# A change to a kernel

A Trainium2 kernel in Tile for eight cores. Each change is traced through the code before it is run; then its result is given, and at the end why.

## The inputs

From the reference program:

~~~python
kernel_name = 'mk_conv_preact_d2_conv_nhwc512_r4_dd1042'
_drawn_inputs = setup_float32
def setup_float32(seed: int=0):
    np.random.seed(seed)
    _w = jnp.asarray
    def _rec_inputs():
        import jax
        import jax.numpy as jnp
        _gk = jax.random.key(0)
        x = -0.0002091 + 1 * jax.random.normal(jax.random.fold_in(_gk, 1), (16, 28, 28, 128), jnp.float32)
        return x
    x = _rec_inputs()
    def _L0_conv_setup():
        import jax, jax.numpy as jnp
        import numpy as np
        from jax import lax
        NUM_GROUPS = 32
        key = jax.random.key(0)
        kx, kw = jax.random.split(key)
        B, H, Wd, Cin = (16, 28, 28, 128)
        filters = 128
        x = jax.random.normal(kx, (B, H, Wd, Cin), dtype=jnp.float32)
        W = jax.random.normal(kw, (3, 3, Cin // NUM_GROUPS, filters), dtype=jnp.float32) * 0.05
        return {'x': x, 'W': W}
    _L0_conv_all = _L0_conv_setup()
    _L0_conv_in = {k: v for k, v in _L0_conv_all.items() if k in ('W',)}
    del _L0_conv_all
    def _L1_conv_setup():
        import jax, jax.numpy as jnp
        import numpy as np
        DIM = 128
        HEADS = 16
        HEAD_DIM = DIM // HEADS
        K = 7
        R = (K - 1) // 2
        SCALE = HEAD_DIM ** (-0.5)
        key = jax.random.key(0)
        k0, k1, k2, k3 = jax.random.split(key, 4)
        x = jax.random.normal(k0, (8, 56, 56, DIM), jnp.float32)
        w_qkv = jax.random.normal(k1, (DIM, 3 * DIM), jnp.float32) * 0.02
        b_qkv = jnp.zeros((3 * DIM,), jnp.float32)
        rpb = jax.random.normal(k2, (HEADS, 2 * K - 1, 2 * K - 1), jnp.float32) * 0.02
        w_proj = jax.random.normal(k3, (DIM, DIM), jnp.float32) * 0.02
        b_proj = jnp.zeros((DIM,), jnp.float32)
        return {'x': x, 'w_qkv': w_qkv, 'b_qkv': b_qkv, 'rpb': rpb, 'w_proj': w_proj, 'b_proj': b_proj}
    _L1_conv_all = _L1_conv_setup()
    _L1_conv_in = {k: v for k, v in _L1_conv_all.items() if k in ('w_qkv', 'b_qkv', 'rpb', 'w_proj', 'b_proj')}
    del _L1_conv_all
    return {'x': x, 'L0_conv_W': _L0_conv_in['W'], 'L1_conv_w_qkv': _L1_conv_in['w_qkv'], 'L1_conv_b_qkv': _L1_conv_in['b_qkv'], 'L1_conv_rpb': _L1_conv_in['rpb'], 'L1_conv_w_proj': _L1_conv_in['w_proj'], 'L1_conv_b_proj': _L1_conv_in['b_proj']}
def setup_float32(seed=0):
    import zlib
    import numpy as np
    out = dict(_drawn_inputs(seed))
    spreads = {'L1_conv_b_qkv': (0.0, 0.416), 'L1_conv_b_proj': (0.0, 0.1)}
    factors = {'L1_conv_w_qkv': 8.0, 'L1_conv_rpb': 8.0, 'L1_conv_w_proj': 2.697}
    for name, (base, spread) in spreads.items():
        noise = np.random.default_rng([zlib.crc32(name.encode()), seed]).standard_normal(out[name].shape)
        drawn = base * np.exp(spread * noise) if base else spread * noise
        out[name] = jnp.asarray(drawn.astype(out[name].dtype))
    for name, factor in factors.items():
        out[name] = (out[name] * factor).astype(out[name].dtype)
    return out
def setup_inputs():
    return {k: jnp.asarray(v).astype(jnp.bfloat16) for k, v in setup_float32(0).items()}
~~~

## The kernel

This version passes the check below.

~~~python
import numpy as np
import ml_dtypes
import concourse.bass as bass
import concourse.tile as tile
from concourse import mybir
from concourse.libnrt import (
    TRN2_NUM_CORES_PER_NODE,
    PhysicalAddress,
    get_dma_mask_from_physical,
    logical_to_physical_core_id,
)
BF = mybir.dt.bfloat16
F32 = mybir.dt.float32
ACT = mybir.ActivationFunctionType
OP = mybir.AluOpType
SCALE = 8.0 ** -0.5
IOFF = 44
IW = 200
NK = 121
BANDS = [(0, 8, 0, 0), (8, 4, 5, 1), (12, 4, 9, 1), (16, 4, 13, 1), (20, 8, 17, 2)]
NQ = [8, 4, 8]
SLOTS = [
    [(0, 0)],
    [(0, 1), (0, 2)],
    [(0, 4)],
    [(0, 3), (1, 0)],
    [(1, 1), (1, 2), (1, 3), (2, 1)],
    [(1, 4), (2, 0)],
    [(2, 4), (3, 0)],
    [(2, 2), (2, 3), (3, 1), (3, 2)],
    [(3, 4), (4, 1)],
    [(4, 0)],
    [(4, 2), (4, 3)],
    [(4, 4)],
    [(3, 3)],
]
BLOCKS = [(0, 8), (8, 13)]
PIECES = [(0, 448), (448, 336)]
def input_shard_spec():
    return {"x": (("core_a", "core_b", "hbm"), None, None, None)}
def _start(t, q):
    return max(0, q - 3) if t == 0 else (q if t == 1 else min(q, 4))
def _shift(t, q):
    return 6 - q if t == 0 else 3 - q
def _consts():
    c = np.zeros((128, 0), np.float32)
    where = {}
    def put(name, a):
        nonlocal c
        full = np.zeros((128, a.shape[1]), np.float32)
        full[: a.shape[0]] = a
        where[name] = (c.shape[1], a.shape[1])
        c = np.concatenate([c, full], axis=1)
    p = np.arange(128)
    put("ident", np.eye(128))
    put("blk", (p[:, None] // 4 == p[None, :] // 4).astype(np.float32))
    put("rep", (np.arange(4)[:, None] == p[None, :] % 4).astype(np.float32))
    ts = np.zeros((117, 11, 99))
    for sh in range(-4, 7):
        for m in range(99):
            b = m % 11 + sh
            if 0 <= b < 13:
                ts[m // 11 * 13 + b, sh + 4, m] = 1
    put("ts", ts.reshape(117, 1089))
    cm = np.zeros((99, 20))
    kc = np.arange(99) % 11
    off = 0
    for t in range(3):
        for q in range(NQ[t]):
            s = _start(t, q)
            cm[:, off] = (kc >= s) & (kc < s + 7)
            off += 1
    put("cm", cm)
    for lo in range(7):
        base = 0 if lo < 3 else (2 if lo < 5 else 4)
        m = np.zeros((99, IW))
        for r in range(99):
            dh = r // 11 + base
            if lo <= dh <= lo + 6:
                m[r, r + IOFF] = 1
        put(f"i{lo}", m)
    put("qm", ((p[:, None] // 8) % 8 == np.arange(8)[None, :]).astype(np.float32))
    for q in (64, 32, 16):
        put(f"mk{q}", (np.arange(16)[None, :] % (128 // q) == p[:, None] // q).astype(np.float32))
        put(f"is{q}", (p[:, None] % q == np.arange(q)[None, :]).astype(np.float32))
    return c.astype(ml_dtypes.bfloat16), where
def kernel(tc, ins, outs):
    nc = tc.nc
    x, W = ins["x"], ins["L0_conv_W"]
    wqkv, bqkv = ins["L1_conv_w_qkv"], ins["L1_conv_b_qkv"]
    rpb, wproj, bproj = ins["L1_conv_rpb"], ins["L1_conv_w_proj"], ins["L1_conv_b_proj"]
    out = outs[0]
    carr, where = _consts()
    cdram = nc.inline_tensor(carr, name="ctab")
    gdram = nc.inline_tensor(
        (np.equal.outer(np.arange(128) // 4, np.arange(128) // 4) * 0.25).astype(np.float32), name="gtab"
    )
    with (
        tc.tile_pool(name="const", bufs=1) as cp,
        tc.tile_pool(name="work", bufs=2) as wp,
        tc.tile_pool(name="pp", bufs=6) as pp,
        tc.tile_pool(name="psS", bufs=2, space=bass.MemoryType.PSUM) as psS,
        tc.tile_pool(name="psO", bufs=2, space=bass.MemoryType.PSUM) as psO,
        tc.tile_pool(name="psW", bufs=2, space=bass.MemoryType.PSUM) as psW,
    ):
        land = cp.tile([112, 8, 14 * 128], BF, name="land")
        res = cp.tile([112, 14 * 128], BF, name="res")
        nconst = carr.shape[1]
        ct = cp.tile([128, nconst], BF, name="ct")
        def C(name, rows=128):
            o, n = where[name]
            return ct[0:rows, o : o + n]
        e1, e2, e3 = where["ts"][0], where["i0"][0], where["qm"][0]
        xt = []
        for i in range(2):
            xt.append(cp.tile([112, 7, 128], BF, name=f"xt{i}"))
        rp = cp.tile([16, 169], BF, name="rp")
        gm = cp.tile([128, 128], F32, name="gm")
        w4 = cp.tile([4, 9, 128], BF, name="w4")
        wq = cp.tile([128, 384], BF, name="wq")
        wpj = cp.tile([128, 128], BF, name="wpj")
        bq = cp.tile([128, 3], BF, name="bq")
        bp = cp.tile([128, 1], BF, name="bp")
        def ldx(i):
            nc.sync.dma_start(
                out=xt[i][:], in_=x[i].rearrange("h w c -> (h w) c").rearrange("(p k) c -> p k c", k=7)
            )
        nc.scalar.dma_start(out=ct[:, 0:e1], in_=cdram[:, 0:e1])
        ldx(0)
        nc.scalar.dma_start(out=w4[:], in_=W.rearrange("a b i o -> i (a b) o"))
        nc.sync.dma_start(out=gm[:], in_=gdram[:, :])
        nc.gpsimd.dma_start(out=rp[:], in_=rpb.rearrange("n a b -> n (a b)"))
        ldx(1)
        nc.scalar.dma_start(out=ct[:, e1:e2], in_=cdram[:, e1:e2])
        nc.sync.dma_start(out=wq[:], in_=wqkv[:, :])
        nc.sync.dma_start(out=ct[:, e2:e3], in_=cdram[:, e2:e3])
        nc.sync.dma_start(out=bq[:], in_=bqkv.rearrange("(a p) -> p a", p=128))
        nc.sync.dma_start(out=ct[:, e3:], in_=cdram[:, e3:])
        nc.sync.dma_start(out=wpj[:], in_=wproj[:, :])
        nc.sync.dma_start(out=bp[:], in_=bproj.rearrange("(p a) -> p a", a=1))
        xnp, vm = [], []
        for i in range(2):
            xnp.append(cp.tile([128, 30, 30], BF, name=f"xnp{i}"))
            vm.append([cp.tile([128, 5, 8, 17], BF, name=f"vm{i}{r}") for r in range(5)])
        mhalf = cp.tile([128, 1], F32, name="mhalf")
        warm = cp.tile([128, 512], BF, name="warm")
        nc.vector.memset(warm[:], 0)
        nc.gpsimd.memset(mhalf[:], -0.5)
        def zero_xnp(i):
            nc.gpsimd.memset(xnp[i][:].rearrange("p a b -> p (a b)").bitcast(mybir.dt.uint32), 0)
        def fill_pads(i):
            for r in range(5):
                nc.gpsimd.memset(vm[i][r][:, :, :, 16:17], 1.0)
            nc.gpsimd.memset(kT[i][:, :, 308:316], 0)
            nc.gpsimd.memset(xs[i][:, :, 308:316], 0)
        def heat(n):
            pz = psS.tile([128, 2, 512], F32, name="pz", tag="S")
            for u in range(n):
                nc.tensor.matmul(pz[:, u % 2, :], warm[:, 0:128], warm[:], start=True, stop=True)
        wd = cp.tile([128, 9, 128], BF, name="wd")
        pwt = []
        def wd_spread():
            pw = psS.tile([128, 2, 512], F32, name="pw", tag="S")
            pwt.extend([pw[:, 0, 0:384], pw[:, 1, 0:384]])
            pw = psO.tile([128, 384], F32, name="pw2", tag="O")
            pwt.append(pw[:])
            for a in range(3):
                nc.tensor.matmul(pwt[a], C("rep", 4), w4[:, 3 * a : 3 * a + 3, :], start=True, stop=True)
        def wd_mask(a):
            src, eng = pwt[a].rearrange("p (t c) -> p t c", c=128), nc.vector
            if a == 2:
                ws = wp.tile([128, 3, 128], BF, name="ws")
                nc.scalar.copy(ws[:], src)
                src, eng = ws[:], nc.gpsimd
            eng.tensor_tensor(
                wd[:, 3 * a : 3 * a + 3, :], src, C("blk").unsqueeze(1).broadcast_to([128, 3, 128]), OP.mult
            )
        bqs = cp.tile([128, 3], F32, name="bqs")
        def make_bq():
            nc.vector.tensor_scalar(bqs[:, 0:1], bq[:, 0:1], SCALE, None, OP.mult)
            nc.vector.tensor_copy(bqs[:, 1:3], bq[:, 1:3])
        tT = []
        coff = [0, 8 * 16, 12 * 16]
        qoff = [0, 8, 12]
        rT = cp.tile([128, 48], BF, name="rT")
        te = cp.tile([128, 11, 3, 16], BF, name="te")
        def make_rT():
            pt = psO.tile([128, 3, 16], BF, name="rtp", tag="O")
            for k, b in enumerate((0, 2, 4)):
                nc.tensor.transpose(pt[0:117, k, :], rp[:, 13 * b : 13 * b + 117], C("ident", 16)[:, 0:16])
            nc.scalar.copy(rT[0:117, :], pt[0:117].rearrange("p k n -> p (k n)"))
        def shift_T():
            pt = psS.tile([128, 2, 512], F32, name="ttp", tag="S")
            for u in range(11):
                s = 99 * (10 - u)
                nc.tensor.matmul(
                    pt[0:99, u // 6, 48 * (u % 6) : 48 * (u % 6) + 48],
                    C("ts", 117)[:, s : s + 99],
                    rT[0:117, :],
                    start=True,
                    stop=True,
                )
            for h, n in ((0, 6), (1, 5)):
                nc.scalar.activation(
                    te[0:99, 6 * h : 6 * h + n].rearrange("p u k n -> p (u k n)"), pt[0:99, h, 0 : 48 * n], ACT.Exp
                )
        def mask_T():
            tt = cp.tile([128, 3, 320], BF, name="tT")
            for t in range(3):
                nq = NQ[t]
                u0 = 0 if t == 0 else 3
                for k in range(3):
                    nc.vector.tensor_tensor(
                        tt[0:99, k, coff[t] : coff[t] + 16 * nq].rearrange("p (n q) -> p n q", q=nq),
                        te[0:99, u0 : u0 + nq, k, :].rearrange("p u n -> p n u"),
                        C("cm", 99)[:, qoff[t] : qoff[t] + nq].unsqueeze(1).broadcast_to([99, 16, nq]),
                        OP.mult,
                    )
            tT.extend(tt[:, k] for k in range(3))
        ET = {}
        def build_E(rt, t):
            nr, nq = NQ[rt], NQ[t]
            q = nr * nq
            w = 64 * nq
            ps = psS.tile([128, 2, 512], F32, name="es", tag="S")
            for r in range(nr):
                dsh = _shift(rt, r)
                lo = _start(rt, r) + dsh
                k = 0 if lo < 3 else (1 if lo < 5 else 2)
                s = IOFF + 11 * (dsh - 2 * k)
                l = C(f"i{lo}", 99)[:, s : s + 128]
                o = ps[:, r // 4, 0:w].rearrange("p (h q) -> p h q", q=4 * nq)[
                    :, :, r % 4 * nq : r % 4 * nq + nq
                ]
                nc.tensor.matmul(o, l, tT[k][0:99, coff[t] : coff[t] + 16 * nq], start=True, stop=True)
            e = cp.tile([128, 16, q], BF, name=f"E{rt}{t}")
            nc.scalar.copy(
                e[0:NK].rearrange("p h (a q) -> p a h q", q=4 * nq),
                ps[0:NK, 0 : nr // 4, 0:w].rearrange("p a (h q) -> p a h q", q=4 * nq),
            )
            ET[rt, t] = e
        gst = {}
        def stats(key, parts):
            st = wp.tile([128, 2, 6], F32, name="st")
            for h in range(2):
                nc.vector.bn_stats(st[:, h, :], parts[h])
            gst[key] = st
        def moments(key):
            st = gst[key]
            mv = wp.tile([128, 2], F32, name="mv")
            nc.vector.bn_aggr(mv[:], st[:].rearrange("p a b -> p (a b)"))
            nc.vector.scalar_tensor_tensor(mv[:, 1:2], mv[:, 0:1], mv[:, 0:1], mv[:, 1:2], OP.mult, OP.add)
            gst[key] = mv
        def group(key, pool=psW, tag="w"):
            pg = pool.tile([128, 2], F32, name="pg", tag=tag)
            nc.tensor.matmul(pg[:], gm[:], gst[key][:], start=True, stop=True)
            gst[key] = pg
        def invstd(key):
            pg = gst[key]
            gs = wp.tile([128, 2], F32, name="gs")
            nc.vector.tensor_copy(gs[:], pg[:])
            sq = wp.tile([128, 1], F32, name="sq")
            nc.vector.tensor_tensor(sq[:], gs[:, 0:1], gs[:, 0:1], OP.mult)
            ve = wp.tile([128, 1], F32, name="ve")
            nc.vector.scalar_tensor_tensor(ve[:], gs[:, 1:2], 1e-5, sq[:], OP.add, OP.subtract)
            rs = wp.tile([128, 1], F32, name="rs")
            nc.gpsimd.tensor_tensor(rs[:], ve[:], mhalf[:], OP.pow)
            gst[key] = (gs, rs)
        xb = [cp.tile([128, 784], BF, name=f"xb{i}") for i in range(2)]
        xT, x1, kT, qb, at, xs, wn = [], [], [], [], [], [], []
        for i in range(2):
            xT.append(cp.tile([128, 784], BF, name=f"xT{i}"))
            x1.append(cp.tile([128, 784], BF, name=f"x1{i}"))
            kT.append(cp.tile([128, 5, 316], BF, name=f"kT{i}"))
            xs.append(cp.tile([128, 5, 316], BF, name=f"xs{i}"))
            qb.append(cp.tile([128, 8, 28, 28], BF, name=f"qb{i}"))
            at.append(cp.tile([128, 28, 28], BF, name=f"at{i}"))
            wn.append(cp.tile([128, 384], BF, name=f"wn{i}"))
        ptt = {}
        def load_T(i):
            pt = psW.tile([128, 7, 112], BF, name="xtp", tag="w")
            for k in range(7):
                nc.tensor.transpose(pt[:, k, :], xt[i][:, k, :], C("ident", 112)[:, 0:112])
            ptt[i] = pt
        def stats1(i):
            flat = ptt[i][:].rearrange("c k p -> c (k p)")
            stats((0, i), [flat[:, 0:392], flat[:, 392:784]])
            nc.scalar.copy(xT[i][:].rearrange("c (p k) -> c k p", k=7), ptt[i][:])
        def norm1(i):
            gs, rs = gst[0, i]
            nc.vector.tensor_scalar(
                xnp[i][:, 1:29, 1:29],
                xT[i][:].rearrange("c (h w) -> c h w", w=28),
                gs[:, 0:1],
                rs[:],
                OP.subtract,
                OP.mult,
            )
        pct = {}
        def conv(i, h, hook=None):
            pool, tag = (psW, "w") if i == 0 else (psO, "O")
            pc = pool.tile([128, 14, 28], F32, name="pc", tag=tag)
            pct[i, h] = pc
            for t in range(9):
                if t == 5 and hook:
                    hook()
                kh, kw = divmod(t, 3)
                nc.tensor.matmul(
                    pc[:],
                    wd[:, t, :],
                    xnp[i][:, 14 * h + kh : 14 * h + kh + 14, kw : kw + 28],
                    start=(t == 0),
                    stop=(t == 8),
                )
        def resid1(i, h):
            sl = slice(392 * h, 392 * h + 392)
            nc.vector.tensor_tensor(x1[i][:, sl], pct[i, h][:].rearrange("c a b -> c (a b)"), xT[i][:, sl], OP.add)
            if h == 0:
                gst[1, i] = wp.tile([128, 2, 6], F32, name="st")
            nc.vector.bn_stats(gst[1, i][:, h, :], x1[i][:, sl])
        def strips(i, eng, cols=range(5)):
            v = x1[i][:].rearrange("c (h w) -> c h w", w=28)
            for c in cols:
                eng.tensor_copy(xs[i][:, c, 0:308].rearrange("c (a b) -> c a b", b=11), v[:, :, BANDS[c][2] : BANDS[c][2] + 11])
        bqf = [cp.tile([128, 1], F32, name=f"bqf{i}") for i in range(2)]
        mh = [cp.tile([128, 2], BF, name=f"mh{i}") for i in range(2)]
        def wscale(i):
            gs, rs = gst[1, i]
            nc.vector.tensor_scalar(wn[i][:], wq[:], rs[:], None, OP.mult)
            nc.vector.tensor_copy(mh[i][:, 0:1], gs[:, 0:1])
            nc.vector.tensor_tensor(mh[i][:, 1:2], gs[:, 0:1], mh[i][:, 0:1], OP.subtract)
        def qbias(i):
            pb = psW.tile([128, 2], F32, name="pb", tag="w")
            for a, c in ((0, 0), (1, 256)):
                for u in range(2):
                    nc.tensor.matmul(
                        pb[:, a : a + 1], wn[i][:, c : c + 128], mh[i][:, u : u + 1], start=(u == 0), stop=(u == 1)
                    )
            nc.vector.scalar_tensor_tensor(bqf[i][:], pb[:, 0:1], -SCALE, bqs[:, 0:1], OP.mult, OP.add)
            bv = wp.tile([128, 1], BF, name="bv")
            nc.vector.tensor_tensor(bv[:], bqs[:, 2:3], pb[:, 1:2], OP.subtract)
            gst["bv", i] = bv
        def make_bcol(i):
            pb = psW.tile([128, 1], F32, name="pbr", tag="w")
            nc.tensor.matmul(pb[:], wpj[:], gst["bv", i][:], start=True, stop=True)
            bc = wp.tile([128, 1], F32, name="bc")
            nc.vector.tensor_tensor(bc[:], pb[:], bp[:], OP.add)
            nc.scalar.activation(xb[i][:], x1[i][:], ACT.Identity, bias=bc[:])
        def kproj(i, cols=range(5), dve=False):
            for c in cols:
                pk = psW.tile([128, 308], F32, name="pk", tag="w")
                nc.tensor.matmul(
                    pk[:], wn[i][:, 128:256], xs[i][:, c, 0:308], start=True, stop=True
                )
                (nc.vector.tensor_copy if dve else nc.scalar.copy)(kT[i][:, c, 0:308], pk[:])
        qTt = {}
        def qproj(i, h):
            if h == 0:
                qTt[i] = wp.tile([128, 784], BF, name="qT")
            pq = psW.tile([128, 392], F32, name="pq", tag="w")
            sl = slice(392 * h, 392 * h + 392)
            nc.tensor.matmul(pq[:], wn[i][:, 0:128], x1[i][:, sl], start=True, stop=True)
            nc.scalar.activation(qTt[i][:, sl], pq[:], ACT.Identity, bias=bqf[i][:], scale=SCALE)
        def qexpand(i, r0, r1, ns=range(8)):
            sl = slice(28 * r0, 28 * r1)
            for n in ns:
                nc.vector.tensor_scalar(
                    qb[i][:, n].rearrange("c a b -> c (a b)")[:, sl],
                    qTt[i][:, sl],
                    C("qm")[:, n : n + 1],
                    None,
                    OP.mult,
                )
        def vproj(i, r, dve=False):
            kr = BANDS[r][2]
            for cs in ((0, 1, 2), (3, 4)):
                n = len(cs)
                pv = psW.tile([128, 4, 128], F32, name="pv", tag="w")
                for u, c in enumerate(cs):
                    nc.tensor.matmul(
                        pv[:, u, :],
                        xs[i][:, c, 11 * kr : 11 * kr + 128],
                        wn[i][:, 256:384],
                        start=True,
                        stop=True,
                    )
                dst = vm[i][r][0:NK, cs[0] : cs[0] + n, :, 0:16]
                src = pv[0:NK, 0:n, :].rearrange("p t (a d) -> p t a d", d=16)
                (nc.vector.tensor_copy if dve else nc.scalar.copy)(dst, src)
        live = {}
        def tiles_of(si):
            off, res_ = 0, []
            for r, c in SLOTS[si]:
                q = BANDS[r][1] * BANDS[c][1]
                res_.append((r, c, off, q))
                off += q
            return res_, off
        def scores(i, si):
            S = psS.tile([128, 2, 512], F32, name="S", tag="S")
            P = pp.tile([128, 1024], BF, name="P")
            info, width = tiles_of(si)
            n = len(info)
            for r, c, off, q in info:
                q0, nr, kr, _ = BANDS[r]
                c0, ncl, _, _ = BANDS[c]
                for hh in range(2):
                    pr = slice(64 * hh, 64 * hh + 64)
                    nc.tensor.matmul(
                        S[:, hh, 8 * off : 8 * off + 8 * q].rearrange("p (h a b) -> p h a b", h=8, b=ncl),
                        kT[i][pr, c, 11 * kr : 11 * kr + 128],
                        qb[i][pr, :, q0 : q0 + nr, c0 : c0 + ncl],
                        start=True,
                        stop=True,
                        tile_position=(64 * hh, 0),
                    )
            nc.scalar.activation(
                P[0:NK, 0 : 16 * width].rearrange("p (t a x) -> p t a x", t=n, a=2),
                S[0:NK, :, 0 : 8 * width].rearrange("p a (t x) -> p t a x", t=n),
                ACT.Exp,
            )
            live[i, si] = P
        def weigh(i, si):
            P = live[i, si]
            runs = []
            for r, c, off, q in tiles_of(si)[0]:
                ty = (BANDS[r][3], BANDS[c][3])
                if runs and runs[-1][0] == ty:
                    runs[-1][3] += 1
                else:
                    runs.append([ty, off, q, 1])
            for ty, off, q, n in runs:
                for eng, h0, h1 in ((nc.gpsimd, 0, 6), (nc.vector, 6, 16)):
                    pv_ = P[0:NK, 16 * off : 16 * off + 16 * n * q].rearrange("p (t x) -> p t x", t=n)[
                        :, :, h0 * q : h1 * q
                    ]
                    ev = ET[ty][0:NK, h0:h1].rearrange("p h q -> p (h q)").unsqueeze(1)
                    eng.tensor_tensor(pv_, pv_, ev.broadcast_to([NK, n, (h1 - h0) * q]), OP.mult)
        def mix(i, si):
            P = live.pop((i, si))
            info, width = tiles_of(si)
            units = []
            step = 2 if len(info) > 2 else len(info)
            for a in range(0, len(info), step):
                us = info[a : a + step]
                A = psO.tile([128, 3, 8, 17], F32, name="A", tag="O")
                q = us[0][3]
                nh = 128 // q
                for u, (r, c, off, _) in enumerate(us):
                    for z in range(16 // nh):
                        ps_ = slice(z * nh // 2, (z + 1) * nh // 2)
                        nc.tensor.matmul(
                            A[:, u, ps_, :],
                            P[0:NK, 16 * off + 128 * z : 16 * off + 128 * z + 128],
                            vm[i][r][0:NK, c, ps_, :],
                            start=True,
                            stop=True,
                        )
                n = len(us)
                R = wp.tile([128, 2, 8], F32, name="R", bufs=4)
                nc.vector.reciprocal(R[:, 0:n, :], A[:, 0:n, :, 16])
                Rm = wp.tile([128, 2, 8, 2], F32, name="Rm", bufs=4)
                nc.vector.tensor_tensor(
                    Rm[:, 0:n].rearrange("p u a b -> p (u a) b"),
                    R[:, 0:n].rearrange("p u a -> p (u a)").unsqueeze(2).broadcast_to([128, 8 * n, 2]),
                    C(f"mk{q}").rearrange("p (a b) -> p a b", b=2).unsqueeze(1).broadcast_to([128, n, 8, 2])
                    if n > 1
                    else C(f"mk{q}").rearrange("p (a b) -> p a b", b=2),
                    OP.mult,
                )
                An = wp.tile([128, 2, 8, 2, 8], BF, name="An", bufs=4)
                nc.vector.tensor_tensor(
                    An[:, 0:n].rearrange("p u a b d -> p (u a) b d"),
                    A[:, 0:n, :, 0:16].rearrange("p u a (b d) -> p (u a) b d", d=8),
                    Rm[:, 0:n].rearrange("p u a b -> p (u a) b").unsqueeze(3).broadcast_to([128, 8 * n, 2, 8]),
                    OP.mult,
                )
                units.append((us, An))
            live["u", i, si] = units
        def turn(i, si):
            T = psW.tile([128, 64], F32, name="T", tag="w")
            info = tiles_of(si)[0]
            for us, An in live.pop(("u", i, si)):
                for u, (r, c, off, q) in enumerate(us):
                    nc.tensor.matmul(
                        T[:, off : off + q],
                        An[:, u].rearrange("p a b d -> p (a b d)"),
                        C(f"is{q}"),
                        start=True,
                        stop=True,
                    )
            runs = []
            for r, c, off, q in info:
                if runs and runs[-1][0] == r and runs[-1][1] + runs[-1][4] == c:
                    runs[-1][4] += 1
                else:
                    runs.append([r, c, off, q, 1])
            for r, c, off, q, n in runs:
                q0, nr, _, _ = BANDS[r]
                c0, ncl, _, _ = BANDS[c]
                nc.scalar.copy(
                    at[i][:, q0 : q0 + nr, c0 : c0 + n * ncl].rearrange("p a (t b) -> p t a b", t=n),
                    T[:, off : off + n * q].rearrange("p (t a b) -> p t a b", t=n, b=ncl),
                )
        def project(i, b):
            t0, n = PIECES[b]
            k = n // 112
            po = psW.tile([112, 4, 128], F32, name="po", tag="w")
            a2 = at[i][:].rearrange("c a b -> c (a b)")[:, t0 : t0 + n].rearrange("c (p k) -> c p k", k=k)
            x2 = xb[i][:, t0 : t0 + n].rearrange("c (p k) -> c p k", k=k)
            for u in range(k):
                nc.tensor.matmul(po[:, u, :], x2[:, :, u], C("ident"), start=True, stop=False)
                nc.tensor.matmul(po[:, u, :], a2[:, :, u], wpj[:], start=False, stop=True)
            c0 = 128 * (7 * i + 4 * b)
            nc.scalar.copy(res[:, c0 : c0 + 128 * k], po[:, 0:k, :].rearrange("p k c -> p (k c)"))
        def start():
            zero_xnp(0)
            heat(5)
            zero_xnp(1)
            fill_pads(0)
            fill_pads(1)
            load_T(0)
            stats1(0)
            wd_spread()
            moments((0, 0))
            make_rT()
            heat(1)
            group((0, 0))
            wd_mask(0)
            invstd((0, 0))
            wd_mask(2)
            wd_mask(1)
            load_T(1)
            shift_T()
            norm1(0)
            stats1(1)
            moments((0, 1))
            mask_T()
            conv(0, 0, lambda: group((0, 1), psO, "O"))
            invstd((0, 1))
            conv(0, 1)
            norm1(1)
            resid1(0, 0)
            resid1(0, 1)
            moments((1, 0))
            build_E(0, 0)
            build_E(0, 1)
            strips(0, nc.gpsimd, range(0, 3))
            conv(1, 0)
            build_E(0, 2)
            build_E(1, 0)
            conv(1, 1, lambda: group((1, 0)))
            invstd((1, 0))
            make_bq()
            resid1(1, 0)
            strips(0, nc.gpsimd, range(3, 5))
            wscale(0)
            build_E(1, 1)
            build_E(1, 2)
            build_E(2, 1)
            qbias(0)
            qproj(0, 0)
            kproj(0, (0,))
            qexpand(0, 0, 8)
            kproj(0, (1,))
            build_E(2, 0)
            qproj(0, 1)
            make_bcol(0)
            resid1(1, 1)
            moments((1, 1))
        todo = [
            lambda: [kproj(0, (2,)), kproj(0, (3,)), vproj(0, 0)],
            lambda: [kproj(0, (4,)), qexpand(0, 8, 18, range(0, 4))],
            lambda: [vproj(0, 1), qexpand(0, 8, 18, range(4, 8)), build_E(2, 2)],
            lambda: [vproj(0, 2), group((1, 1)), invstd((1, 1)), strips(1, nc.gpsimd, range(0, 2))],
            lambda: [qexpand(0, 18, 28, range(0, 4)), strips(1, nc.gpsimd, range(2, 4))],
            lambda: [qexpand(0, 18, 28, range(4, 8)), strips(1, nc.gpsimd, range(4, 5))],
            lambda: [vproj(0, 3), wscale(1)],
            lambda: [qbias(1), qproj(1, 0)],
            lambda: [vproj(0, 4), kproj(1, (0,), True)],
            lambda: [qproj(1, 1), kproj(1, (1,), True)],
            lambda: [kproj(1, (2,), True), qexpand(1, 0, 8, range(0, 4))],
            lambda: [qexpand(1, 0, 8, range(4, 8)), kproj(1, (3,))],
            lambda: [vproj(1, 0), kproj(1, (4,))],
            lambda: [qexpand(1, 8, 18, range(0, 4)), vproj(1, 1)],
            lambda: [qexpand(1, 8, 18, range(4, 8)), make_bcol(1)],
            lambda: [vproj(1, 2, True)],
            lambda: [qexpand(1, 18, 28, range(0, 4))],
            lambda: [qexpand(1, 18, 28, range(4, 8))],
            lambda: [vproj(1, 3, True)],
            lambda: [vproj(1, 4, True)],
        ]
        def attend(cc):
            def ship(pieces):
                for arm in tc.SwitchCoreId([mybir.EngineType.Pool, mybir.EngineType.SP], n=TRN2_NUM_CORES_PER_NODE):
                    rank = arm.logical % 8
                    for i, b in pieces:
                        t0, n = PIECES[b]
                        k = n // 112
                        cs = slice(128 * (7 * i + 4 * b), 128 * (7 * i + 4 * b + k))
                        sem = cc.sems[2 * i + b]
                        ov = out.rearrange("(r i) h w c -> i r (h w) c", i=2)[i][:, t0 : t0 + n, :].rearrange(
                            "r (p k) c -> p r (k c)", k=k
                        )
                        if rank:
                            dst_phys = logical_to_physical_core_id(
                                arm.logical - rank, arm.node_id_4, trn_type="TRN2"
                            )
                            pa = PhysicalAddress.from_phys(dst_phys)
                            mask = get_dma_mask_from_physical(arm.pa.phys, dst_phys)
                            cc.remote_dma(
                                land[:, rank, cs],
                                res[:, cs],
                                remote_sem=sem,
                                pid=pa.pnc,
                                routing_id=pa.rid,
                                dma_engine_mask=mask,
                            )
                        else:
                            inc = 0
                            for r in range(1, 8):
                                sp = logical_to_physical_core_id(arm.logical + r, arm.node_id_4, trn_type="TRN2")
                                inc += bin(get_dma_mask_from_physical(sp, arm.pa.phys)).count("1")
                            nc.sync.dma_start(out=ov[:, 0:1], in_=res[:, cs].unsqueeze(1))
                            if (i, b) == (0, 0):
                                cc.wait_entry_barrier(synchronizes=[land[:]])
                            cc.wait_inc(sem, inc, acquire=[land[:, :, cs]])
                            nc.sync.dma_start(out=ov[:, 1:8], in_=land[:, 1:8, cs])
            seq = [(i, si) for i in range(2) for si in range(13)]
            LAG = 3
            n = len(seq)
            for k in range(n + LAG + 1):
                if k < n:
                    scores(*seq[k])
                if LAG <= k < n + LAG:
                    mix(*seq[k - LAG])
                if k > LAG:
                    turn(*seq[k - LAG - 1])
                if k < n:
                    weigh(*seq[k])
                if k > LAG:
                    i, si = seq[k - LAG - 1]
                    for b in range(2):
                        if si == BLOCKS[b][1] - 1:
                            project(i, b)
                if todo:
                    todo.pop(0)()
                if k == 18:
                    ship([(0, 0), (0, 1)])
            ship([(1, 0), (1, 1)])
        with tc.collective(replica_groups=[list(range(8))], shared_outs=[land[:]], sems=4) as cc:
            with tc.manual_schedule(
                engines={
                    mybir.EngineType.PE,
                    mybir.EngineType.Activation,
                    mybir.EngineType.DVE,
                    mybir.EngineType.Pool,
                }
            ):
                start()
                attend(cc)
~~~

## The check

Each version is built for the chip and then run in the instruction-level simulator with its race detector on. The run must end, and the outputs must be finite and agree with the reference within bounds. A version can fail by a data race, a semaphore race, a deadlock, NaN or inf, wrong values, a read of memory that it has not written, or a refusal by the build. The simulator fills memory that was never written with NaN and refuses most reads of bytes that still belong to an earlier tile. Tile gives a tile its slot at its first write; tiles of one tag take their slots in the order in which the code first writes them, while other ready work may be reordered; a deadlock over slots is found when the kernel is built.

## Change 1, to the kernel above

~~~diff
--- before.py
+++ after.py
@@ -35,6 +35,7 @@
     [(3, 3)],
 ]
 BLOCKS = [(0, 8), (8, 13)]
+QROWS = [(0, 8), (8, 12), (20, 8)]
 PIECES = [(0, 448), (448, 336)]
 def input_shard_spec():
     return {"x": (("core_a", "core_b", "hbm"), None, None, None)}
@@ -273,7 +274,7 @@
             x1.append(cp.tile([128, 784], BF, name=f"x1{i}"))
             kT.append(cp.tile([128, 5, 316], BF, name=f"kT{i}"))
             xs.append(cp.tile([128, 5, 316], BF, name=f"xs{i}"))
-            qb.append(cp.tile([128, 8, 28, 28], BF, name=f"qb{i}"))
+            qb.append([cp.tile([128, 8, n, 28], BF, name=f"qb{i}{n0}") for n0, n in QROWS])
             at.append(cp.tile([128, 28, 28], BF, name=f"at{i}"))
             wn.append(cp.tile([128, 384], BF, name=f"wn{i}"))
         ptt = {}
@@ -354,22 +355,16 @@
                 )
                 (nc.vector.tensor_copy if dve else nc.scalar.copy)(kT[i][:, c, 0:308], pk[:])
         qTt = {}
-        def qproj(i, h):
-            if h == 0:
-                qTt[i] = wp.tile([128, 784], BF, name="qT")
-            pq = psW.tile([128, 392], F32, name="pq", tag="w")
-            sl = slice(392 * h, 392 * h + 392)
-            nc.tensor.matmul(pq[:], wn[i][:, 0:128], x1[i][:, sl], start=True, stop=True)
-            nc.scalar.activation(qTt[i][:, sl], pq[:], ACT.Identity, bias=bqf[i][:], scale=SCALE)
-        def qexpand(i, r0, r1, ns=range(8)):
-            sl = slice(28 * r0, 28 * r1)
+        def qproj(i, b):
+            r0, n = QROWS[b]
+            qTt[i, b] = wp.tile([128, n * 28], BF, name=f"qT{b}")
+            pq = psW.tile([128, n * 28], F32, name="pq", tag="w")
+            nc.tensor.matmul(pq[:], wn[i][:, 0:128], x1[i][:, 28 * r0 : 28 * (r0 + n)], start=True, stop=True)
+            nc.scalar.activation(qTt[i, b][:], pq[:], ACT.Identity, bias=bqf[i][:], scale=SCALE)
+        def qexpand(i, b, ns=range(8)):
             for n in ns:
                 nc.vector.tensor_scalar(
-                    qb[i][:, n].rearrange("c a b -> c (a b)")[:, sl],
-                    qTt[i][:, sl],
-                    C("qm")[:, n : n + 1],
-                    None,
-                    OP.mult,
+                    qb[i][b][:, n].rearrange("c a b -> c (a b)"), qTt[i, b][:], C("qm")[:, n : n + 1], None, OP.mult
                 )
         def vproj(i, r, dve=False):
             kr = BANDS[r][2]
@@ -402,13 +397,15 @@
             n = len(info)
             for r, c, off, q in info:
                 q0, nr, kr, _ = BANDS[r]
+                b = 0 if r == 0 else (2 if r == 4 else 1)
+                q0 -= QROWS[b][0]
                 c0, ncl, _, _ = BANDS[c]
                 for hh in range(2):
                     pr = slice(64 * hh, 64 * hh + 64)
                     nc.tensor.matmul(
                         S[:, hh, 8 * off : 8 * off + 8 * q].rearrange("p (h a b) -> p h a b", h=8, b=ncl),
                         kT[i][pr, c, 11 * kr : 11 * kr + 128],
-                        qb[i][pr, :, q0 : q0 + nr, c0 : c0 + ncl],
+                        qb[i][b][pr, :, q0 : q0 + nr, c0 : c0 + ncl],
                         start=True,
                         stop=True,
                         tile_position=(64 * hh, 0),
@@ -419,7 +416,7 @@
                 ACT.Exp,
             )
             live[i, si] = P
-        def weigh(i, si):
+        def weigh(i, si, engs=(0, 1)):
             P = live[i, si]
             runs = []
             for r, c, off, q in tiles_of(si)[0]:
@@ -429,16 +426,17 @@
                 else:
                     runs.append([ty, off, q, 1])
             for ty, off, q, n in runs:
-                for eng, h0, h1 in ((nc.gpsimd, 0, 6), (nc.vector, 6, 16)):
+                for eng, h0, h1 in [((nc.gpsimd, 0, 7), (nc.vector, 7, 16))[e] for e in engs]:
                     pv_ = P[0:NK, 16 * off : 16 * off + 16 * n * q].rearrange("p (t x) -> p t x", t=n)[
                         :, :, h0 * q : h1 * q
                     ]
                     ev = ET[ty][0:NK, h0:h1].rearrange("p h q -> p (h q)").unsqueeze(1)
                     eng.tensor_tensor(pv_, pv_, ev.broadcast_to([NK, n, (h1 - h0) * q]), OP.mult)
-        def mix(i, si):
+        def mix(i, si, filler=None):
             P = live.pop((i, si))
             info, width = tiles_of(si)
             units = []
+            todo_n = []
             step = 2 if len(info) > 2 else len(info)
             for a in range(0, len(info), step):
                 us = info[a : a + step]
@@ -458,6 +456,11 @@
                 n = len(us)
                 R = wp.tile([128, 2, 8], F32, name="R", bufs=4)
                 nc.vector.reciprocal(R[:, 0:n, :], A[:, 0:n, :, 16])
+                todo_n.append((us, A, q, n, R))
+            if filler:
+                filler()
+            todo_m = []
+            for us, A, q, n, R in todo_n:
                 Rm = wp.tile([128, 2, 8, 2], F32, name="Rm", bufs=4)
                 nc.vector.tensor_tensor(
                     Rm[:, 0:n].rearrange("p u a b -> p (u a) b"),
@@ -467,6 +470,8 @@
                     else C(f"mk{q}").rearrange("p (a b) -> p a b", b=2),
                     OP.mult,
                 )
+                todo_m.append((us, A, n, Rm))
+            for us, A, n, Rm in todo_m:
                 An = wp.tile([128, 2, 8, 2, 8], BF, name="An", bufs=4)
                 nc.vector.tensor_tensor(
                     An[:, 0:n].rearrange("p u a b d -> p (u a) b d"),
@@ -560,32 +565,29 @@
             qbias(0)
             qproj(0, 0)
             kproj(0, (0,))
-            qexpand(0, 0, 8)
-            kproj(0, (1,))
+            qexpand(0, 0)
             build_E(2, 0)
-            qproj(0, 1)
-            make_bcol(0)
             resid1(1, 1)
             moments((1, 1))
         todo = [
-            lambda: [kproj(0, (2,)), kproj(0, (3,)), vproj(0, 0)],
-            lambda: [kproj(0, (4,)), qexpand(0, 8, 18, range(0, 4))],
-            lambda: [vproj(0, 1), qexpand(0, 8, 18, range(4, 8)), build_E(2, 2)],
+            lambda: [kproj(0, (1,)), kproj(0, (2,)), vproj(0, 0), qproj(0, 1)],
+            lambda: [kproj(0, (4,)), qexpand(0, 1, range(0, 4))],
+            lambda: [kproj(0, (3,)), vproj(0, 1), qexpand(0, 1, range(4, 8)), build_E(2, 2)],
             lambda: [vproj(0, 2), group((1, 1)), invstd((1, 1)), strips(1, nc.gpsimd, range(0, 2))],
-            lambda: [qexpand(0, 18, 28, range(0, 4)), strips(1, nc.gpsimd, range(2, 4))],
-            lambda: [qexpand(0, 18, 28, range(4, 8)), strips(1, nc.gpsimd, range(4, 5))],
-            lambda: [vproj(0, 3), wscale(1)],
-            lambda: [qbias(1), qproj(1, 0)],
-            lambda: [vproj(0, 4), kproj(1, (0,), True)],
-            lambda: [qproj(1, 1), kproj(1, (1,), True)],
-            lambda: [kproj(1, (2,), True), qexpand(1, 0, 8, range(0, 4))],
-            lambda: [qexpand(1, 0, 8, range(4, 8)), kproj(1, (3,))],
+            lambda: [qproj(0, 2), make_bcol(0), strips(1, nc.gpsimd, range(2, 4))],
+            lambda: [qexpand(0, 2, range(0, 4)), strips(1, nc.gpsimd, range(4, 5)), wscale(1)],
+            lambda: [vproj(0, 3), qbias(1), qexpand(0, 2, range(4, 8))],
+            lambda: [qproj(1, 0), vproj(0, 4)],
+            lambda: [kproj(1, (0,)), qexpand(1, 0, range(0, 4))],
+            lambda: [kproj(1, (1,), True), qexpand(1, 0, range(4, 8))],
+            lambda: [kproj(1, (2,)), qproj(1, 1)],
+            lambda: [kproj(1, (3,), True), qexpand(1, 1, range(0, 4))],
             lambda: [vproj(1, 0), kproj(1, (4,))],
-            lambda: [qexpand(1, 8, 18, range(0, 4)), vproj(1, 1)],
-            lambda: [qexpand(1, 8, 18, range(4, 8)), make_bcol(1)],
+            lambda: [qexpand(1, 1, range(4, 8)), vproj(1, 1)],
+            lambda: [make_bcol(1), qproj(1, 2)],
             lambda: [vproj(1, 2, True)],
-            lambda: [qexpand(1, 18, 28, range(0, 4))],
-            lambda: [qexpand(1, 18, 28, range(4, 8))],
+            lambda: [qexpand(1, 2, range(0, 4))],
+            lambda: [qexpand(1, 2, range(4, 8))],
             lambda: [vproj(1, 3, True)],
             lambda: [vproj(1, 4, True)],
         ]
@@ -629,14 +631,18 @@
             LAG = 3
             n = len(seq)
             for k in range(n + LAG + 1):
-                if k < n:
-                    scores(*seq[k])
-                if LAG <= k < n + LAG:
-                    mix(*seq[k - LAG])
                 if k > LAG:
                     turn(*seq[k - LAG - 1])
                 if k < n:
-                    weigh(*seq[k])
+                    scores(*seq[k])
+                    weigh(*seq[k], (0,))
+                def fill():
+                    if 1 <= k <= n:
+                        weigh(*seq[k - 1], (1,))
+                if LAG <= k < n + LAG:
+                    mix(*seq[k - LAG], fill)
+                else:
+                    fill()
                 if k > LAG:
                     i, si = seq[k - LAG - 1]
                     for b in range(2):
~~~

### Trace

1. The hunks in order.
- `QROWS` adds three query-row bands: rows 0-7, 8-19 and 20-27.
- `qb[i]` becomes three const tiles `[128,8,n,28]`. The total is still 28 rows.
- `qproj(i,b)` writes one tile `qT{b}` per band and a `pq` of n*28 fp32 (tag "w"). `qexpand(i,b)` writes whole bands.
- `scores` picks band b and makes `q0` relative to it.
- `weigh` takes `engs`, and the head split moves from 6 to 7.
- `mix` is split into three passes (matmul with reciprocal, `Rm`, `An`), with a filler after the first. Tags O, R, Rm and An are touched.
- `start` loses `kproj(0,(1,))`, `qproj(0,1)` and `make_bcol(0)`.
- `todo` is reordered.
- The loop order becomes turn, scores, Pool weigh, mix with the DVE weigh of k-1, project, todo.

2. Shapes and indices. `pq` holds 224, 336 and 224 fp32, each within the 512 of one bank. For r=1,2,3, q0 = 8,12,16 minus 8 gives 0,4,8, and with nr=4 the last row is 12, the band's size. For r=4, 20-20=0 with nr=8. For r=0, q0=0. The `qm` pointer scalar and the bf16 operands of `qexpand` keep their types. The qT tags take 2×(448+672+448) = 3136 bytes against 2×1568 = 3136 before, so SBUF does not grow.

3. Timing frame. `todo[j]` is issued at the end of trip k=j. `scores(0,si)` is at k=si and `scores(1,si)` at k=13+si. `mix` for seq s is at k=s+3, `turn` at s+4.

4. Is `kT[0]` written before each read? Column 0 comes from `start`. todo0 writes columns 1 and 2, todo1 column 4, todo2 column 3.
- k=0 slot (0,0) reads column 0.
- k=1 slots (0,1),(0,2) read columns 1 and 2, written at the end of k=0.
- k=2 slot (0,4) reads column 4, written at the end of k=1.
- k=3 slots (0,3),(1,0) read column 3, written at the end of k=2.
Each write precedes its read by one trip. `xs[0]` is filled in `start`.

5. Is `qb[0]` written first? Band 0 comes from `qexpand(0, 0)` in `start`, after `qproj(0, 0)`. Band 1 has `qproj(0,1)` in todo0 and its expansions in todo1 and todo2. The first r=1 slot is (1,0) at k=3. Band 2 has `qproj(0,2)` in todo4, with expansions in todo5 and todo6. The first r=4 slot is (4,1) in slot 8, at k=8. All eight values of `n` are present in time.

6. `vm[0]` and E tables. `vproj(0,0)` is in todo0 and first mixed at k=3. `vproj(0,1)` is in todo2; slot 3 mixes at k=6. `vproj(0,2)` is in todo3; slot 4 holds (2,1) and mixes at k=7. `vproj(0,3)` is in todo6; slot 6 holds (3,0) and mixes at k=9. `vproj(0,4)` is in todo7; slot 8 mixes at k=11. `ET[2,2]` is built in todo2 and first used by slot 11. `ET[2,0]` and the other seven come from `start`.

7. Image 1 chain. `invstd((1,1))` is in todo3, strips in todo3 to todo5, `wscale(1)` in todo5, `qbias(1)` in todo6, `qproj(1,0)` in todo7. Band 0 expands in todo8 and todo9, against a read at k=13. `kT[1]` columns 0 to 4 are written in todo8 to todo12, and the first reads are at k=13,14,14,16,15. Band 1 has `qproj` in todo10 and expansions in todo11 and todo13, against a read at k=16. Band 2 runs todo14, todo16, todo17, against k=21. `vm[1]` r=0 is todo12 against k=16, r=1 todo13 against k=19, r=2 todo15 against k=20, r=3 todo18 against k=22, r=4 todo19 against k=24. None is late.

8. Small work tiles, bufs=2. Does moving `make_bcol(0)` lose `bv`? `bv` for image 0 is written in `start` and read in todo4. The second `bv` is written in todo6 into the other slot and read in todo14. `xb[0]` is written in todo4, and `project(0,0)` follows turn of slot 7 at k=11. `xb[1]` is written in todo14, with `project(1,0)` at k=24. `gs` and `rs` of (1,1) are the fourth allocation and are read by `wscale(1)` in todo5, with no later allocation. Each `qT{b}` tag has exactly two tiles for two slots.

9. Is every P weighed on both halves before its mix? The Pool half, heads 0-6, runs at k=s. `fill` runs the DVE half, heads 7-15, for `seq[k-1]` when `1 <= k <= n`. At k=1,2 the `else: fill()` branch runs it, and at k=3 to 26 `mix` runs it. At k=26 it covers seq[25]. `mix` pops `live` for k-3, while `weigh` looks up k-1, which is still present. P is therefore complete at s+1, ahead of s+3. `fill` closes over k but is called in the same trip. The live P tiles at `scores(k)` are k-3 to k, four against `bufs=6`. The head slices `h0*q:h1*q` and `ET[ty][0:NK, h0:h1]` cover 0-7 and 7-16 with no gap.

10. Can the split `mix` deadlock on tag O? Slots with four tiles (4 and 7) have `step = 2` and allocate two `A` tiles, both held until the `An` pass. psO has `bufs=2`, so both fit. Slots with one or two tiles use one. From k=5 on, the first `A` of a trip needs a slot released by an `An` multiply of an earlier trip. That multiply is on DVE ahead of this trip's reciprocals and needs only `Rm` and an `An` slot. No todo item uses tag O, and the `conv(1,·)` tiles are released by `resid1(1,0)` and `resid1(1,1)` in `start`. The filler between the passes waits on the Exp of k-1, issued a trip earlier, so it adds no cycle.

11. R, Rm and An have `bufs=4`, and a trip allocates at most two of each. `An` from trip k is read by `turn` at the start of k+1, before `mix` of k+1 allocates more. Three at most are live. Two `A` tiles live at once sit in different banks, and DVE alone reads them after the PE writes.

12. Tags w and S under the manual order. `T`, `pq`, `pk`, `pv`, `pb` and `po` each have their reader issued directly after their matmuls, before the next "w" tile is allocated. With `turn` first, the ACT order is at-copies, Exp(k), the copy of `project` in the trips that have one, then the todo copies. `turn(k-4)` waits on the previous trip's `An`, which depends on nothing issued later. `S` is released by its own Exp. Every dependency points backward in program order.

13. Output path. `project(0,1)` follows turn of slot 12 at k=16, ahead of `ship` at k=18. `project(1,1)` runs at k=29, where turn covers seq[25], ahead of the final `ship`. The `sems` increments and waits are untouched.

14. Weighing. No read precedes its write, no tag is oversubscribed, and the arithmetic is unchanged. The riskiest new accesses are `scores` at k=3 reading `kT[0]` column 3 and band 1 of `qb[0]`, closed by the third todo line `kproj(0, (3,)), vproj(0, 1), qexpand(0, 1, range(4, 8))`. The two `A` tiles held together come next, closed by `psO` having `bufs=2`. The forecast is a pass.

Verdict before the run: it passes the check (chance of passing: 90 in 100).

### Result

The version passed the check.

## Why change 1 passed

A near version read memory that it had not written, or went out of bounds:

~~~text
concourse.bass_interp.WorkerFailure: Worker process crashed during simulation: 1 (exit code 1), 2 (exit code 1), 3 (exit code 1), 4 (exit code 1), 5 (exit code 1), 6 (exit code 1), 7 (exit code 1), 8 (exit code 1)
Worker 1 raised RuntimeError: Attempt to read data for sbuf tensor kT0_161 (id: 40) accessed memory that's uninitialized
(The other workers' errors are in this exception's `raised`, and on stderr.)
~~~

From that version to this one:

~~~diff
--- before.py
+++ after.py
@@ -572,6 +572,6 @@
         todo = [
             lambda: [kproj(0, (1,)), kproj(0, (2,)), vproj(0, 0), qproj(0, 1)],
-            lambda: [kproj(0, (3,)), qexpand(0, 1, range(0, 4))],
-            lambda: [kproj(0, (4,)), vproj(0, 1), qexpand(0, 1, range(4, 8)), build_E(2, 2)],
+            lambda: [kproj(0, (4,)), qexpand(0, 1, range(0, 4))],
+            lambda: [kproj(0, (3,)), vproj(0, 1), qexpand(0, 1, range(4, 8)), build_E(2, 2)],
             lambda: [vproj(0, 2), group((1, 1)), invstd((1, 1)), strips(1, nc.gpsimd, range(0, 2))],
             lambda: [qproj(0, 2), make_bcol(0), strips(1, nc.gpsimd, range(2, 4))],
~~~

`attend` issues `scores(*seq[k])` before `todo.pop(0)()` in each trip, so item j of `todo` first serves the scores of trip j+1. The rule comes from the code: a column of `kT[0]` must be written by `kproj` in `start` or in an item numbered below the first trip whose slot names it. `SLOTS` does not visit the columns in rising order: slot 2 is `[(0, 4)]` and slot 3 is `[(0, 3), (1, 0)]`. Column 4 is read at k=2 and column 3 at k=3.

This version matches that order with no trip to spare: `kproj(0, (4,))` stands in the second item (end of k=1) and `kproj(0, (3,))` in the third (end of k=2).

The near version had the two swapped, so `kproj(0, (4,))` came at the end of k=2, after the scores of slot 2. That matmul reads `kT[i][pr, c, 11 * kr : 11 * kr + 128]` with c=4, kr=0, elements 0 to 127; `fill_pads` writes only 308:316. The message reports an uninitialized read of `kT0_161`; it names no instruction, but the `scores` matmul is the only reader of `kT`, and slot 2 is the only slot that the swap leaves ahead of its write. In the earlier kernel column 4 was also written in the second item, which kept it safe. A run on a chip: not run.

The trace in hindsight. The forecast was right. Step 4 decided it by setting each `kproj` against the first slot that reads its column, including column 4 at k=2. Step 4's "Each write precedes its read by one trip" holds for columns 1 to 4; column 0 comes from `start`. Step 2 slips in "the last row is 12": 12 is the end of the slice and the last row read is 11, inside the band. Step 11 is loose, though not false, in "Three at most are live": `turn` reads the previous trip's `An` before `mix` allocates, and a trip allocates two at most, so the count in program order is two; `bufs=4` covers it. Step 14 named column 3 as the riskiest read, while the near version broke on column 4, which has the same margin. The build settles the slot question of step 10: two `A` tiles on `psO` gave no deadlock.

To carry over. When producers are moved between the deferred items of a software-pipelined loop, list the first trip that reads each slice from the slot table itself, since it need not run in index order, and check that the write is issued in an earlier trip.
